# A change to a kernel

A Trainium2 kernel in raw Bass. Each change is traced through the code before it is run; then its result is given, and at the end why.

## The inputs

From the reference program:

~~~python
kernel_name = 'mk_metaformer_d1_conv_nhwc256_08bf8b'
~~~

The reference program's inputs, by name, type and shape:

~~~text
x: float32 [8, 64, 64, 256]
L0_conv_mask_h: float32 [8, 64, 64]
L0_conv_mask_w: float32 [8, 64, 64]
L0_conv_Wq: float32 [256, 256]
L0_conv_bq: float32 [256]
L0_conv_Wk: float32 [256, 256]
L0_conv_bk: float32 [256]
L0_conv_Wv: float32 [256, 256]
L0_conv_bv: float32 [256]
L0_conv_Wlepe: float32 [5, 5, 1, 256]
L0_conv_blepe: float32 [256]
L0_conv_Wo: float32 [256, 256]
L0_conv_bo: float32 [256]
L0_ffn_gate_w: float32 [256, 8]
L0_ffn_gate_b: float32 [8]
L0_ffn_w1: float32 [8, 256, 1024]
L0_ffn_b1: float32 [8, 1024]
L0_ffn_w2: float32 [8, 1024, 256]
L0_ffn_b2: float32 [8, 256]
~~~

## The kernel

This version passes the check below. Parts that the changes do not touch are left out, as marked.

~~~python
import math
from contextlib import ExitStack
import numpy as np
import concourse.bass as bass
# ... lines 5 to 10 stand in the diff
AX_X = mybir.AxisListType.X
P = 128
HEADS = 8
KEY_DIM = 32
VCOLS = KEY_DIM + 1
LINES = 4
PAD = 2
# ... lines 18 to 23 stand in the diff
    def __init__(self, half, par, inside):
        self.half, self.par, self.inside = half, par, inside
    def plus(self, off):
        total = self.par + off
        return Step(self.half + total // 2, total % 2, self.inside)
# ... lines 29 to 38 left out
        for par in range(2):
# ... lines 40 to 42 left out
def done(n):
    return n + (1 + CREDIT)
def freed(n, buffers):
    return n + (1 + CREDIT - buffers)
def metaformer_kernel(nc, x, mask_h, mask_w, wqT, bq, wkT, bk, wvT, bv, wlepe, blepe, woT, bo,
                      gate_w, gate_b, w1, b1, w2, b2, out):
    IMGS, H, W, C = x.shape
    E, _, F = w1.shape
    TOK = IMGS * H * W
    IMG_TOK = H * W
    KC = C // P
    DC = P // HEADS
    STEPS = H // LINES
    ST = LINES * W
    TT = ST // P
    CAP = math.ceil(1.25 * TOK / E)
    CHUNKS = CAP // CHUNK
    SLOTS = E * CAP
    FB = F // P
    CT = CHUNK // P
    PW = W + 2 * PAD
# ... lines 64 to 141 stand in the diff
        rp = sb("rp", [P, RT, E])
        r_eq = sb("r_eq", [P, RT, E])
        r_cum = sb("r_cum", [P, RT, E])
        r_oh = sb("r_oh", [P, E, RT])
        r_pos = sb("r_pos", [P, E, RT])
        r_big = sb("r_big", [P, E, RT])
        r_mx = sb("r_mx", [P, RT])
        r_sum = sb("r_sum", [P, RT])
        r_slot = sb("r_slot", [P, RT])
        r_slot_i = sb("r_slot_i", [P, RT], I32)
        r_tok = sb("r_tok", [P, RT])
        r_pair = sb("r_pair", [P, RT, 2], I32)
        r_reset = sb("r_reset", [P, E, RT])
        r_run = sb("r_run", [P, E])
# ... lines 156 to 161 stand in the diff
        ps_o = ps_t[:, :].rearrange("p (t n) -> p t n", t=TT)[:, :, 0:VROW].rearrange(
            "p t (n d) -> p t n d", n=HEADS)
        consts = sem("consts_loaded")
        made = sem("constants_made")
        bk_scaled = sem("bk_scaled")
        x_load = [sem(f"x_load{n}") for n in range(2)]
        qk_stored = [sem(f"qk_stored{n}") for n in range(2)]
        v1_stored = [sem(f"v1_stored{n}") for n in range(2)]
        v_load = [sem(f"v_load{n}") for n in range(2)]
        xr_load = [sem(f"xr_load{n}") for n in range(2)]
        x2_stored = [sem(f"x2_stored{n}") for n in range(2)]
        lg_stored = [sem(f"lg_stored{n}") for n in range(2)]
        stat1, eps1, rstd1, xn_ready = sem("stat1"), sem("eps1"), sem("rstd1"), sem("xn_ready")
        xT_ready, xnT_sb_ready = sem("xT_ready"), sem("xnT_sb_ready")
        q_ready, k_ready, v_ready = sem("q_ready"), sem("k_ready"), sem("v_ready")
        q_sb, k_sb, v_sb = sem("q_sb"), sem("k_sb"), sem("v_sb")
        vT_ready, vT_sb = sem("vT_ready"), sem("vT_sb")
        conv_done = sem("conv_done")
        chain = sem("vector_chain")
        s_ready, sub_done = sem("s_ready"), sem("sub_done")
        e_ready, eT_ready, eT_sb = sem("e_ready"), sem("eT_ready"), sem("eT_sb")
        o_ready, o_sb = sem("o_ready"), sem("o_sb")
        staged, xb_ready = sem("staged"), sem("xb_ready")
        oT_ready, oT_done, y_ready, x2_ready = sem("oT_ready"), sem("oT_done"), sem("y_ready"), sem("x2_ready")
        stat2, eps2, rstd2, hn_ready = sem("stat2"), sem("eps2"), sem("rstd2"), sem("hn_ready")
        hT_ready, hT_done, g_ready, lg_ready = sem("hT_ready"), sem("hT_done"), sem("g_ready"), sem("lg_ready")
        passed = sem("passed")
        table_cleared = sem("table_cleared")
# ... lines 190 to 198 stand in the diff
        fT_ready, fT_done, h_ready, relu_done, f_ready, y_taken, yo_ready = (
            sem(n) for n in ("fT_ready", "fT_done", "h_ready", "relu_done", "f_ready", "y_taken", "yo_ready"))
# ... lines 201 to 210 stand in the diff
            return b * (STEPS // 2) + s.half
        def tokens_rows(dram, b, s):
            return dram[bass.ds(b * IMG_TOK + s.index * ST, ST), :].rearrange("(t p) c -> p t c", p=P)
        def tokens_cols(dram, b, s, s2):
            img = dram[bass.ds(b * IMG_TOK, IMG_TOK), :].rearrange("(h w) c -> h w c", w=W)
            cols = img[:, bass.ds(s.index * LINES, LINES), :].rearrange("h (t s2) c -> h t s2 c", s2=2)
            return cols[:, :, s2, :]
        @block.sync
        def _(sp):
            for dst, src in ((wq_sb, wqT), (wk_sb, wkT), (wv_sb, wvT), (wo_sb, woT), (gw_sb, gate_w)):
                sp.dma_start(dst[:, :, :], src.rearrange("(c p) n -> p c n", p=P)).then_inc(consts, 16)
# ... lines 222 to 224 left out
            for dst, src in ((bv_sb, bv), (bo_sb, bo), (gb_sb, gate_b)):
                sp.dma_start(dst[:, :], src.partition_broadcast(P)).then_inc(consts, 16)
            sp.dma_start(wl_sb[:, :, :], wlepe.rearrange("(c p) k -> p c k", p=P)).then_inc(consts, 16)
# ... lines 228 to 238 left out
            with sp.Fori(0, IMGS) as b:
                def phase1(s):
# ... lines 241 to 245 left out
                    if q.valid(STEPS):
                        if not q.inside and q.index == 0:
                            sp.wait_ge(staged, b * (2 * STEPS) + CREDIT)
                        cols = bass.ds(q.index * ST, ST)
# ... lines 250 to 263 left out
                def phase2(s):
# ... lines 265 to 276 left out
                    if q.valid(STEPS):
                        sp.wait_ge(x2_ready, done(st_of(b, q)))
# ... lines 279 to 283 left out
                    if q.valid(STEPS):
                        sp.wait_ge(lg_ready, done(st_of(b, q)))
# ... lines 286 to 288 left out
                run_steps(sp, -1, STEPS + 2, LO, HI, phase2, settle)
                for n in range(2):
                    sp.wait_ge(lg_stored[n], b * (16 * STEPS) + (16 * STEPS + 32))
                    settle(sp)
                sp.dma_start(rl[:, :, :], lg_t[bass.ds(b * IMG_TOK, IMG_TOK), :].rearrange(
# ... lines 294 to 334 stand in the diff
        @block.tensor
        def _(pe):
            for s_ in (xT_ready, q_ready, k_ready, v_ready, vT_ready, s_ready, eT_ready, o_ready,
                       oT_ready, y_ready, hT_ready, g_ready, fT_ready, f_ready):
                pe.sem_inc(s_, CREDIT)
            pe.sem_inc(h_ready, CREDIT)
            pe.wait_ge(consts, 16 * CONST_DMAS)
            pe.wait_ge(made, 5)
            def scores(g, par):
                pe.wait_ge(sub_done, freed(g, 1))
                for c in range(KC):
                    for r in range(LINES):
                        for a in range(4):
                            i, e = a // 2, a % 2
                            rows = slice(32 * a, 32 * a + 32)
# ... lines 350 to 355 left out
            def weights_T(g):
                pe.wait_ge(e_ready, done(g))
                pe.wait_ge(o_sb, freed(g, 1))
                for k in range(8):
                    ic, rp_ = k // 2, k % 2
                    src = ex_sb[:, LINES * ic + 2 * rp_:LINES * ic + 2 * rp_ + 2, :].rearrange("p r k -> p (r k)")
                    last = nc.tensor.transpose(ps_t[:, P * k:P * k + P], src, ident[:, :])
                last.then_inc(eT_ready, 1)
            def values(g, par):
                pe.wait_ge(eT_sb, done(g))
                settle(pe)
                for t in range(TT):
                    for c in range(KC):
                        for i in range(2):
                            for e in range(2):
                                for r in range(2):
                                    n = 4 * c + 2 * i + e
                                    rows = slice(64 * r, 64 * r + 64)
# ... lines 374 to 377 left out
            with pe.Fori(0, IMGS) as b:
# ... lines 379 to 424 left out
                def phase2(s):
# ... lines 426 to 459 left out
                    if q3.valid(STEPS):
                        pe.wait_ge(hT_done, done(st_of(b, q3)))
                        pe.wait_ge(lg_ready, freed(st_of(b, q3), 1))
# ... lines 463 to 468 left out
                pe.wait_ge(lg_ready, done(b * STEPS + (STEPS - 1)))
                pe.wait_ge(r_chain, b * R_CHAIN + R_TOTALS)
                nc.tensor.matmul(ps_p[0][:, 0:E], upper[:, :], r_tot[:, :], start=True, stop=True)
                nc.tensor.matmul(ps_p[1][:, 0:E], ones[:, :], r_tot[:, :], start=True, stop=True).then_inc(r_pe, 1)
                pe.wait_ge(r_chain, (b + 1) * R_CHAIN)
            def transposes(n):
                pe.wait_ge(fn_ready, done(n))
                pe.wait_ge(fT_done, freed(n, 1))
                for c in range(KC):
                    for i in range(CT):
# ... lines 479 to 511 stand in the diff
            act.wait_ge(bk_scaled, 1)
            def exps(g):
                act.wait_ge(sub_done, done(g))
                act.wait_ge(eT_ready, freed(g, 1))
                nc.scalar.activation(ex_sb[:, :, :], sc_sb[:, :, :], ACT.Exp).then_inc(e_ready, 1)
            def take_weights_T(g):
                act.wait_ge(eT_ready, done(g))
                act.wait_ge(o_ready, freed(g, 1))
                nc.scalar.activation(exT_sb[:, :, :].rearrange("p k q -> p (k q)"), ps_t[:, :], ACT.Copy
                                     ).then_inc(eT_sb, 1)
            with act.Fori(0, IMGS) as b:
                act.wait_ge(conv_done, b + 1)
                def phase1(s):
# ... lines 525 to 527 left out
                    if s.valid(STEPS):
                        act.wait_ge(vT_ready, done(st_of(b, s)))
                        rows = bass.ds(s.index * LINES + PAD, LINES)
# ... lines 531 to 542 left out
                    if q.valid(STEPS):
# ... lines 544 to 554 left out
                        last.then_inc(k_sb, 1)
                run_steps(act, -1, STEPS, LO, HI, phase1, settle)
                def phase2(s):
# ... lines 558 to 561 left out
                    if q.valid(STEPS):
                        act.wait_ge(hT_ready, done(st_of(b, q)))
                        act.wait_ge(g_ready, freed(st_of(b, q), 1))
                        nc.scalar.activation(hT_sb[:, :, :].rearrange("p c t -> p (c t)"), ps_p[2][:, :], ACT.Copy
                                             ).then_inc(hT_done, 1)
                    if s.valid(STEPS):
                        exps(g)
                run_steps(act, 0, STEPS + 2, LO, HI, phase2, settle)
                act.wait_ge(r_chain, b * R_CHAIN + 2)
                nc.scalar.activation(rp[:, :, :], rl[:, :, :], ACT.Exp).then_inc(r_exp, 1)
# ... lines 572 to 599 stand in the diff
            nc.vector.memset(r_reset[:, :, 1:RT], 1.0)
            nc.vector.memset(r_reset[:, :, 0], 0.0)
            nc.vector.memset(r_cum[:, :, 0], 0.0)
            nc.vector.memset(v_st[:, :, :, :, :], 1.0)
            nc.vector.memset(v1_st[:, :, :, :, :], 1.0)
            nc.vector.memset(v_pad[:, :, :, :], 0.0).then_inc(made, 1)
            dve.wait_ge(consts, 16 * CONST_DMAS)
            nc.vector.tensor_scalar(bk_sb[:, :], bk_sb[:, :], SCALING, None, ALU.mult).then_inc(bk_scaled, 1)
            dve.wait_ge(made, 5)
            dve.wait_ge(r_ready, 5)
            dve.wait_ge(table_cleared, 16 * CLEAR_DMAS)
            links = [0]
            def linked():
                links[0] += 1
                return links[0]
            def chain_restarts():
                if links[0]:
                    dve.wait_ge(chain, links[0])
                    dve.sem_clear(chain)
                links[0] = 0
# ... lines 620 to 646 left out
            def convolution(c, window, out_view, first, count):
                at = [first, 0]
                def taps(k):
                    for tap in range(at[0], min(at[0] + k, first + count)):
                        src = v_pad[:, c, window(tap // 5, tap % 5)[0], window(tap // 5, tap % 5)[1]]
# ... lines 652 to 661 left out
            def no_taps(k):
                pass
            def stats(src, sp_, tiles, out_sem, taps):
                for t in range(tiles):
                    last = nc.vector.bn_stats(stat[:, sp_, t, :], src[:, t, :])
                last.then_inc(chain, 1)
                counted = linked()
                taps(1)
                dve.wait_ge(chain, counted)
                for t in range(tiles):
                    last = nc.vector.bn_aggr(mv[:, sp_, t, :], stat[:, sp_, t, :])
                last.then_inc(out_sem, 1)
            def centred(dst, src, sp_, tiles, ready):
                for t in range(tiles):
                    last = nc.vector.tensor_scalar(dst[:, t, :], src[:, t, :], mv[:, sp_, t, 0:1],
                                                   rstd[:, sp_, t:t + 1], ALU.subtract, ALU.mult)
                last.then_inc(ready, 1)
            def route(b):
                count = [0]
                def link(ins):
                    count[0] += 1
                    ins.then_inc(r_chain, 1)
                    dve.wait_ge(r_chain, b * R_CHAIN + count[0])
# ... lines 685 to 727 left out
            with dve.Fori(0, IMGS) as b:
# ... lines 729 to 769 left out
                def phase2(s):
# ... lines 771 to 782 left out
                    if q.valid(STEPS):
                        dve.wait_ge(oT_ready, done(n))
                        cols = slice(q.index * LINES, q.index * LINES + LINES)
# ... lines 786 to 796 left out
                    if q.valid(STEPS):
# ... lines 798 to 800 left out
                        nc.vector.tensor_tensor(x2_st[:, q.par].rearrange("p t c -> p (t c)"), ps_p[1][:, :],
                                                x_r[:, q.par].rearrange("p t c -> p (t c)"), ALU.add
                                                ).then_inc(x2_ready, 1)
                        taps(1)
                        dve.wait_ge(x2_ready, done(n))
# ... lines 806 to 808 left out
                    if q.valid(STEPS):
                        dve.wait_ge(g_ready, done(n - 1))
                        dve.wait_ge(lg_stored[q.par], half_of(b, q) * 32 + 32)
                        nc.vector.tensor_tensor(
                            lg_st[:, q.par], ps_p[3][:, 0:TT * E].rearrange("p (t e) -> p t e", t=TT),
                            gb_sb[:, :].unsqueeze(1).broadcast_to([P, TT, E]), ALU.add).then_inc(lg_ready, 1)
                    q = s.plus(-2)
                    if q.valid(STEPS):
                        dve.wait_ge(rstd2, n + 1)
                        centred(hn[:, q.par], x2_st[:, q.par], 1, TT, hn_ready)
                    taps(TAPS)
                    chain_restarts()
                    if s.index == 2 * PAIRS - 2:
                        dve.sem_inc(conv_done, 1)
# ... lines 823 to 873 stand in the diff
                           ).then_inc(r_ready, 1)
            pool.wait_ge(made, 3)
            nc.gpsimd.affine_select(out=ident[:, :], in_=ident[:, :], compare_op=ALU.not_equal, fill=1.0,
                                    base=0, pattern=[[-1, P]], channel_multiplier=1).then_inc(made, 1)
            nc.gpsimd.affine_select(out=upper[:, :], in_=ones[:, :], compare_op=ALU.is_gt, fill=0.0,
                                    base=0, pattern=[[1, P]], channel_multiplier=-1).then_inc(made, 1)
            nc.gpsimd.iota(r_slot_i[:, :], pattern=[[1, RT]], base=0, channel_multiplier=RT).then_inc(r_ready, 1)
            nc.gpsimd.iota(tok_g[:, 0, 0:CT, 0:2], pattern=[[CAP, E]], base=0, channel_multiplier=0
                           ).then_inc(r_ready, 1)
            pool.wait_ge(r_ready, 3)
# ... lines 884 to 890 stand in the diff
                               r_pair[:, 0:k, :]).then_inc(table_cleared, 16)
            pool.wait_ge(table_cleared, 16 * CLEAR_DMAS)
            pool.wait_ge(consts, 16 * CONST_DMAS)
            def inverse_deviation(k, tiles, seen, n, eps, eps_sem, out_sem):
                pool.wait_ge(seen, done(n))
                settle(pool)
# ... lines 897 to 901 left out
            with pool.Fori(0, IMGS) as b:
# ... lines 903 to 910 left out
                def phase2(s):
                    q = s.plus(1)
                    if q.valid(STEPS):
                        pool.wait_ge(s_ready, freed(b * (2 * STEPS) + (q.index + STEPS), 2))
                        settle(pool)
                        cols = bass.ds(q.index * LINES, LINES)
# ... lines 917 to 932 left out
                for t in range(RT):
                    nc.gpsimd.indirect_dma_start(
                        out=slot_t, out_offset=bass.IndirectOffsetOnAxis(ap=r_slot_i[:, t:t + 1], axis=0),
                        in_=r_pair[:, t, :], in_offset=None, bounds_check=SLOTS - 1, oob_is_err=False
                    ).then_inc(r_scattered, 16)
                pool.wait_ge(r_scattered, b * (16 * RT) + 16 * RT)
                pool.sem_inc(r_free, 1)
# ... lines 940 to 989 stand in the diff
           L0_conv_bv, L0_conv_Wlepe, L0_conv_blepe, L0_conv_Wo, L0_conv_bo, L0_ffn_gate_w, L0_ffn_gate_b,
           L0_ffn_w1, L0_ffn_b1, L0_ffn_w2, L0_ffn_b2):
    import concourse.bacc as bacc
    from concourse.bass_utils import run_bass_kernel_spmd
    def rows(a):
# ... lines 995 to 1023 left out
~~~

## The check

Each version is built for the chip and then run in the instruction-level simulator with its race detector on. The run must end, and the outputs must be finite and agree with the reference within bounds. A version can fail by a data race, a semaphore race, a deadlock, NaN or inf, wrong values, a read of memory that it has not written, or a refusal by the build. The simulator fills memory that was never written with NaN and refuses most reads of bytes that still belong to an earlier tile. The race detector takes semaphore waits and drains, with what follows from them, as order. Queue order serves between TensorE's matmuls and transposes, except in the row-tile case below; on another engine it does not order a compute instruction's write after an earlier compute instruction's read, whatever the distance. It also counts as data races, when nothing orders them, two engines on one PSUM bank and 32-partition quadrant, reads included; two matmuls from different row tiles of one tiling mode into one bank and quadrant; and two Pool instructions in which different Q7 cores both read or both write the same 16 partitions, the cores being counted from each operand's start partition. A wait on an engine's compute instruction covers its earlier compute instructions. Most reads of SBUF or PSUM bytes last written under another tensor's name are refused, padding included.

## Change 1, to the kernel above

~~~diff
--- before.py
+++ after.py
@@ -5,6 +5,7 @@
 from concourse import mybir
 from concourse.alu_op_type import AluOpType as ALU
 F32 = mybir.dt.float32
+F32R = mybir.dt.float32r
 I32 = mybir.dt.int32
 U32 = mybir.dt.uint32
 ACT = mybir.ActivationFunctionType
@@ -18,6 +19,7 @@
 TAPS = 25
 CREDIT = 2
 CHUNK = 512
+RING = 4
 FLT_MAX = 3.4028234663852886e38
 NO_TOKEN = 1 << 20
 class Step:
@@ -64,78 +66,26 @@
     VROW = HEADS * VCOLS
     RT = IMG_TOK // P
     SCALING = float(KEY_DIM) ** -0.5
-    assert H == W == 64 and C == 256 and CAP % (2 * CHUNK) == 0 and E % 2 == 0
+    assert H == W == 64 and C == 256 and CAP % CHUNK == 0 and 2 * CHUNKS % RING == 0 and E % 2 == 0
     LO, HI = 4, 12
     x_t = x.rearrange("b h w c -> (b h w) c")
     out_t = out.rearrange("b h w c -> (b h w) c")
     v1_t = nc.dram_tensor("v1_rows", [TOK, VROW], F32).ap()
     x2_t = nc.dram_tensor("x2_rows", [TOK, C], F32).ap()
     lg_t = nc.dram_tensor("gate_logits", [TOK, E], F32).ap()
-    slot_t = nc.dram_tensor("slot_table", [SLOTS + 2 * CHUNK, 2], I32).ap()
+    slot_t = nc.dram_tensor("slot_table", [SLOTS + RING * CHUNK, 2], I32).ap()
     with ExitStack() as ctx:
         def sb(name, shape, dt=F32):
             return ctx.enter_context(nc.sbuf_tensor(name, shape, dt))
         def sem(name):
             return ctx.enter_context(nc.semaphore(name))
-        q_img = sb("q_img", [P, KC, IMG_TOK])
-        k_img = sb("k_img", [P, KC, IMG_TOK])
-        v_pad = sb("v_pad", [P, KC, H + 2 * PAD, PW])
-        lepe = sb("lepe", [P, KC, H, W])
-        q_st = sb("q_st", [P, 2, KC, ST])
-        k_st = sb("k_st", [P, 2, KC, ST])
-        v_st = sb("v_st", [P, 2, TT, VCOLS, HEADS])
-        sc_sb = sb("sc_sb", [P, 4 * LINES, 64])
-        ex_sb = sb("ex_sb", [P, 4 * LINES, 64])
-        exT_sb = sb("exT_sb", [P, 8, P])
-        mx_sb = sb("mx_sb", [P, 16])
-        rec_sb = sb("rec_sb", [P, 16])
-        v1_st = sb("v1_st", [P, 2, TT, VCOLS, HEADS])
-        x_in = sb("x_in", [P, 2, TT, C])
-        xn = sb("xn", [P, 2, TT, C])
-        xnT = sb("xnT", [P, KC, ST])
-        oT_sb = sb("oT_sb", [P, KC, ST])
-        o2 = sb("o2", [P, 2, TT, C])
-        x_r, hn = x_in, xn
-        x2_st = sb("x2_st", [P, 2, TT, C])
-        hT_sb = sb("hT_sb", [P, KC, ST])
-        lg_st = sb("lg_st", [P, 2, TT, E])
-        masks = sb("masks", [P, 2, 4, 64])
-        wq_sb, wk_sb, wv_sb, wo_sb = (sb(n, [P, KC, C]) for n in ("wq_sb", "wk_sb", "wv_sb", "wo_sb"))
-        gw_sb = sb("gw_sb", [P, KC, E])
-        gb_sb = sb("gb_sb", [P, E])
-        bq_sb = sb("bq_sb", [P, KC])
-        bk_sb = sb("bk_sb", [P, KC])
-        bv_sb = sb("bv_sb", [P, C])
-        bo_sb = sb("bo_sb", [P, C])
-        wl_sb = sb("wl_sb", [P, KC, TAPS])
-        bl_sb = sb("bl_sb", [P, KC])
         ident = sb("ident", [P, P])
-        upper = sb("upper", [P, P])
-        ones = sb("ones", [P, P])
         stat = sb("stat", [P, 2, 4, 6])
         mv = sb("mv", [P, 2, 4, 2])
         veps = sb("veps", [P, 2, 4])
         rstd = sb("rstd", [P, 2, 4])
         half = sb("half", [P, 4])
-        q_flat = q_img[:, :, :].rearrange("p c t -> p (c t)")
-        k_flat = k_img[:, :, :].rearrange("p c t -> p (c t)")
-        W1N, W2N = KC * F, FB * C
-        w1_sb = [(q_flat, k_flat)[h][:, 0:W1N].rearrange("p (c f) -> p c f", c=KC) for h in range(2)]
-        w2_sb = [(q_flat, k_flat)[h][:, W1N:W1N + W2N].rearrange("p (c f) -> p c f", c=FB) for h in range(2)]
-        b1_sb = [(q_flat, k_flat)[h][:, W1N + W2N:W1N + W2N + FB] for h in range(2)]
-        b2_sb = [(q_flat, k_flat)[h][:, W1N + W2N + FB:W1N + W2N + FB + C] for h in range(2)]
-        l_flat = lepe[:, :, :, :].rearrange("p c h w -> p (c h w)")
-        hm_sb = l_flat[:, 0:FB * CHUNK].rearrange("p (f t) -> p f t", f=FB)
-        fT_sb = l_flat[:, FB * CHUNK:FB * CHUNK + KC * CHUNK].rearrange("p (c t) -> p c t", c=KC)
-        v_flat = v_pad[:, :, :, :].rearrange("p c h w -> p (c h w)")
-        CN = CT * C
-        xg = [v_flat[:, n * CN:(n + 1) * CN].rearrange("p (i c) -> p i c", i=CT) for n in range(2)]
-        fn = v_flat[:, 2 * CN:3 * CN].rearrange("p (i c) -> p i c", i=CT)
-        y_sb = v_flat[:, 3 * CN:4 * CN].rearrange("p (i c) -> p i c", i=CT)
-        r_sb = v_flat[:, 4 * CN:5 * CN].rearrange("p (i c) -> p i c", i=CT)
-        m_sb = v_flat[:, 5 * CN:6 * CN].rearrange("p (i c) -> p i c", i=CT)
-        yo = [v_flat[:, (6 + n) * CN:(7 + n) * CN].rearrange("p (i c) -> p i c", i=CT) for n in range(2)]
-        tok_g = sb("tok_g", [P, 2, CT, 2], I32)
+        tok_g = sb("tok_g", [P, RING, CT, 2], I32)
         tok_s = sb("tok_s", [P, 2, CT], I32)
         prob_s = sb("prob_s", [P, 2, CT])
         rl = sb("rl", [P, RT, E])
@@ -156,6 +106,55 @@
         r_tot = sb("r_tot", [P, E])
         r_base = sb("r_base", [P, E])
         r_first = sb("r_first", [P, E])
+        with ExitStack() as attention:
+            def sba(name, shape, dt=F32):
+                return attention.enter_context(nc.sbuf_tensor(name, shape, dt))
+            q_img = sba("q_img", [P, KC, IMG_TOK])
+            k_img = sba("k_img", [P, KC, IMG_TOK])
+            v_pad = sba("v_pad", [P, KC, H + 2 * PAD, PW])
+            lepe = sba("lepe", [P, KC, H, W])
+            q_st = sba("q_st", [P, 2, KC, ST])
+            k_st = sba("k_st", [P, 2, KC, ST])
+            v_st = sba("v_st", [P, 2, TT, VCOLS, HEADS])
+            sc_sb = sba("sc_sb", [P, 4 * LINES, 64])
+            ex_sb = sba("ex_sb", [P, 4 * LINES, 64])
+            exT_sb = sba("exT_sb", [P, 8, P])
+            mx_sb = sba("mx_sb", [P, 16])
+            rec_sb = sba("rec_sb", [P, 16])
+            v1_st = sba("v1_st", [P, 2, TT, VCOLS, HEADS])
+            x_in = sba("x_in", [P, 2, TT, C])
+            xn = sba("xn", [P, 2, TT, C])
+            xnT = sba("xnT", [P, KC, ST])
+            oT_sb = sba("oT_sb", [P, KC, ST])
+            o2 = sba("o2", [P, 2, TT, C])
+            x_r, hn = x_in, xn
+            x2_st = sba("x2_st", [P, 2, TT, C])
+            hT_sb = sba("hT_sb", [P, KC, ST])
+            lg_st = sba("lg_st", [P, 2, TT, E])
+            masks = sba("masks", [P, 2, 4, 64])
+            wq_sb, wk_sb, wv_sb, wo_sb = (sba(n, [P, KC, C]) for n in ("wq_sb", "wk_sb", "wv_sb", "wo_sb"))
+            gw_sb = sba("gw_sb", [P, KC, E])
+            gb_sb = sba("gb_sb", [P, E])
+            bq_sb = sba("bq_sb", [P, KC])
+            bk_sb = sba("bk_sb", [P, KC])
+            bv_sb = sba("bv_sb", [P, C])
+            bo_sb = sba("bo_sb", [P, C])
+            wl_sb = sba("wl_sb", [P, KC, TAPS])
+            bl_sb = sba("bl_sb", [P, KC])
+            upper = sba("upper", [P, P])
+            ones = sba("ones", [P, P])
+        w1_raw, w2_raw = sb("w1_raw", [P, KC, F]), sb("w2_raw", [P, FB, C])
+        w1_hl = [[sb(f"w1_{part}{n}", [P, KC, F], F32R) for part in ("high", "low")] for n in range(2)]
+        w2_hl = [[sb(f"w2_{part}{n}", [P, FB, C], F32R) for part in ("high", "low")] for n in range(2)]
+        b1_sb = [sb(f"b1_{n}", [P, FB]) for n in range(2)]
+        b2_sb = [sb(f"b2_{n}", [P, C]) for n in range(2)]
+        xg = [sb(f"xg{n}", [P, CT, C]) for n in range(RING)]
+        fn = sb("fn", [P, CT, C])
+        fT_high, fT_low = sb("fT_high", [P, KC, CHUNK], F32R), sb("fT_low", [P, KC, CHUNK], F32R)
+        h_raw = sb("h_raw", [P, FB, CHUNK])
+        h_high, h_low = sb("h_high", [P, FB, CHUNK], F32R), sb("h_low", [P, FB, CHUNK], F32R)
+        y_sb, r_sb, m_sb = (sb(n, [P, CT, C]) for n in ("y_sb", "r_sb", "m_sb"))
+        yo = [sb(f"yo{n}", [P, CT, C]) for n in range(2)]
         ps_s = ctx.enter_context(nc.psum_tensor("ps_s", [P, 2, 512], F32))
         ps_t = ctx.enter_context(nc.psum_tensor("ps_t", [P, 1024], F32))
         ps_p = [ctx.enter_context(nc.psum_tensor(f"ps_p{n}", [P, 512], F32)) for n in range(4)]
@@ -190,9 +189,12 @@
         r_free = sem("r_free")
         rl_load, r_chain, r_exp, r_pe, r_ready, r_scattered = (
             sem(n) for n in ("rl_load", "r_chain", "r_exp", "r_pe", "r_ready", "r_scattered"))
-        w_load = [sem(f"w_load{n}") for n in range(2)]
-        tok_load = [sem(f"tok_load{n}") for n in range(2)]
-        gathered = [sem(f"gathered{n}") for n in range(2)]
+        attention_over, xg_cleared = sem("attention_over"), sem("xg_cleared")
+        w_load, w_high_done, w_split = sem("w_load"), sem("w_high_done"), sem("w_split")
+        b_load = [sem(f"b_load{n}") for n in range(2)]
+        tok_load = [sem(f"tok_load{n}") for n in range(RING)]
+        gathered = [sem(f"gathered{n}") for n in range(RING)]
+        fT_high_done, h_high_done, h_low_done = sem("fT_high_done"), sem("h_high_done"), sem("h_low_done")
         scattered = [sem(f"scattered{n}") for n in range(2)]
         f_aggr, f_eps, f_rstd, fn_ready = (sem(n) for n in ("f_aggr", "f_eps", "f_rstd", "fn_ready"))
         tok_taken, yo_free = sem("tok_taken"), sem("yo_free")
@@ -201,10 +203,22 @@
         CONST_DMAS = 5 + 3 + 3 + 1 + 8
         R_TOTALS = 7 + (E - 1) + 3
         R_CHAIN = R_TOTALS + 12
-        CLEAR_DMAS = math.ceil((SLOTS + 2 * CHUNK) / P / RT)
+        CLEAR_DMAS = math.ceil((SLOTS + RING * CHUNK) / P / RT)
         block = ctx.enter_context(nc.Block())
         def settle(eng):
             eng.sem_inc(passed, 1)
+        def expert_chunks(eng, pair, epar, emit):
+            base = pair * (2 * CHUNKS // RING)
+            first, end = epar * CHUNKS, (epar + 1) * CHUNKS
+            turn, turns_end = -(-first // RING), end // RING
+            for c in range(first, turn * RING):
+                emit(base + c // RING, c % RING)
+            settle(eng)
+            with eng.Fori(turn, turns_end) as h:
+                for ring in range(RING):
+                    emit(base + h, ring)
+            for c in range(turns_end * RING, end):
+                emit(base + c // RING, c % RING)
         def st_of(b, s):
             return b * STEPS + s.index
         def half_of(b, s):
@@ -294,41 +308,45 @@
                     "(p t) e -> p t e", t=RT)).then_inc(rl_load, 16)
             w1_rows = w1.rearrange("e d f -> (e d) f")
             w2_rows = w2.rearrange("e f d -> (e f) d")
-            def weights(e, par):
-                for dst, src in ((w1_sb[par], w1_rows[bass.ds(e * C, C), :]),
-                                 (w2_sb[par], w2_rows[bass.ds(e * F, F), :])):
-                    sp.dma_start(dst, src.rearrange("(c p) n -> p c n", p=P)).then_inc(w_load[par], 16)
-                sp.dma_start(b1_sb[par], b1[:, bass.ds(e * FB, FB)]).then_inc(w_load[par], 16)
-                sp.dma_start(b2_sb[par], b2[bass.ds(e, 1), :].rearrange("a c -> (a c)").partition_broadcast(P)
-                             ).then_inc(w_load[par], 16)
-            def tokens(slots, par):
-                sp.dma_start(tok_g[:, par, :, :], slot_t[slots, :].rearrange("(p i) c -> p i c", i=CT)
-                             ).then_inc(tok_load[par], 16)
-            sp.wait_ge(r_free, IMGS + 1)
-            settle(sp)
-            for par in range(2):
-                tokens(slice(par * CHUNK, (par + 1) * CHUNK), par)
+            def weights(e):
+                for dst, src in ((w1_raw, w1_rows[bass.ds(e * C, C), :]), (w2_raw, w2_rows[bass.ds(e * F, F), :])):
+                    sp.dma_start(dst[:, :, :], src.rearrange("(c p) n -> p c n", p=P)).then_inc(w_load, 16)
+            def biases(e, par):
+                sp.dma_start(b1_sb[par][:, :], b1[:, bass.ds(e * FB, FB)]).then_inc(b_load[par], 16)
+                sp.dma_start(b2_sb[par][:, :], b2[bass.ds(e, 1), :].rearrange("a c -> (a c)").partition_broadcast(P)
+                             ).then_inc(b_load[par], 16)
+            def tokens(slots, ring):
+                sp.dma_start(tok_g[:, ring, :, :], slot_t[slots, :].rearrange("(p i) c -> p i c", i=CT)
+                             ).then_inc(tok_load[ring], 16)
+            def tokens_of_expert(pair, epar):
+                def load(h, ring):
+                    sp.wait_ge(tok_taken, done(h * RING + ring))
+                    settle(sp)
+                    tokens(bass.ds((h * RING + (ring + RING)) * CHUNK, CHUNK), ring)
+                expert_chunks(sp, pair, epar, load)
             sp.wait_ge(staged, 2 * IMGS * STEPS + CREDIT)
             settle(sp)
-            weights(0, 0)
-            weights(1, 1)
-            def tokens_of_expert(pair, epar):
-                with sp.Fori(0, CHUNKS // 2) as jj:
-                    for par in range(2):
-                        n = (pair * CHUNKS + (jj + epar * (CHUNKS // 2))) * 2 + par
-                        sp.wait_ge(tok_taken, done(n))
-                        settle(sp)
-                        tokens(bass.ds((n + 2) * CHUNK, CHUNK), par)
+            weights(0)
+            sp.wait_ge(attention_over, 1)
+            for ring in range(RING):
+                tokens(slice(ring * CHUNK, (ring + 1) * CHUNK), ring)
+            for par in range(2):
+                biases(par, par)
+            sp.wait_ge(w_split, 1)
+            weights(1)
             with sp.Fori(0, E // 2 - 1) as pair:
                 for epar in range(2):
+                    sp.wait_ge(w_split, pair * 2 + (epar + 2))
+                    settle(sp)
+                    weights(pair * 2 + (epar + 2))
                     tokens_of_expert(pair, epar)
                     sp.wait_ge(y_taken, pair * (2 * CHUNKS) + ((epar + 1) * CHUNKS + CREDIT))
                     settle(sp)
-                    weights(pair * 2 + (epar + 2), epar)
+                    biases(pair * 2 + (epar + 2), epar)
             for epar in range(2):
                 tokens_of_expert(E // 2 - 1, epar)
-            for par in range(2):
-                sp.wait_ge(tok_load[par], 16 * (E * CHUNKS // 2 + 1))
+            for ring in range(RING):
+                sp.wait_ge(tok_load[ring], 16 * (E * CHUNKS // RING + 1))
             for n in range(2):
                 sp.wait_ge(x2_stored[n], 32 * IMGS * STEPS + 64)
                 sp.wait_ge(scattered[n], 16 * CT * (E * CHUNKS // 2))
@@ -479,33 +497,43 @@
                         last = nc.tensor.transpose(ps_p[c][:, P * i:P * i + P], fn[:, i, P * c:P * c + P],
                                                    ident[:, :])
                 last.then_inc(fT_ready, 1)
+            def products(psum, terms):
+                passes = [(a[i], b[j]) for i, j in ((0, 0), (1, 0), (0, 1)) for a, b in terms]
+                for k, (a, b) in enumerate(passes):
+                    last = nc.tensor.matmul(psum, a, b, start=(k == 0), stop=(k == len(passes) - 1))
+                return last
             transposes(0)
             with pe.Fori(0, E // 2) as pair:
                 for par in range(2):
-                    pe.wait_ge(w_load[par], pair * 64 + 64)
+                    pe.wait_ge(w_split, pair * 2 + (par + 1))
                     settle(pe)
                     with pe.Fori(0, CHUNKS) as j:
                         n = pair * (2 * CHUNKS) + (j + par * CHUNKS)
                         pe.wait_ge(fT_done, done(n))
                         for f in range(FB):
                             pe.wait_ge(relu_done, n * FB + (f + 1))
-                            for c in range(KC):
-                                last = nc.tensor.matmul(ps_s[:, f % 2, :], w1_sb[par][:, c, P * f:P * f + P],
-                                                        fT_sb[:, c, :], start=(c == 0), stop=(c == KC - 1))
-                            last.then_inc(h_ready, 1)
+                            cols = slice(P * f, P * f + P)
+                            products(ps_s[:, f % 2, :],
+                                     [([w[:, c, cols] for w in w1_hl[par]], (fT_high[:, c, :], fT_low[:, c, :]))
+                                      for c in range(KC)]).then_inc(h_ready, 1)
                         pe.wait_ge(y_taken, freed(n, 1))
                         for i in range(CT):
                             if i == 2:
                                 transposes(n + 1)
+                            rows = slice(P * i, P * i + P)
+                            k = 0
                             for f in range(FB):
                                 if i == 0:
-                                    pe.wait_ge(relu_done, n * FB + (f + 1 + CREDIT))
-                                last = nc.tensor.matmul(ps_t[:, C * i:C * i + C], hm_sb[:, f, P * i:P * i + P],
-                                                        w2_sb[par][:, f, :], start=(f == 0), stop=(f == FB - 1))
+                                    pe.wait_ge(h_low_done, n * FB + (f + 1 + CREDIT))
+                                for x_, w_ in ((h_high, 0), (h_high, 1), (h_low, 0)):
+                                    last = nc.tensor.matmul(ps_t[:, C * i:C * i + C], x_[:, f, rows],
+                                                            w2_hl[par][w_][:, f, :], start=(k == 0),
+                                                            stop=(k == 3 * FB - 1))
+                                    k += 1
                         last.then_inc(f_ready, 1)
         @block.scalar
         def _(act):
-            for s_ in (xnT_sb_ready, q_sb, k_sb, vT_sb, e_ready, eT_sb, hT_done, fT_done, relu_done):
+            for s_ in (xnT_sb_ready, q_sb, k_sb, vT_sb, e_ready, eT_sb, hT_done, fT_high_done, relu_done):
                 act.sem_inc(s_, CREDIT)
             act.wait_ge(consts, 16 * CONST_DMAS)
             act.wait_ge(made, 5)
@@ -572,28 +600,54 @@
             def take_fT(n):
                 act.wait_ge(fT_ready, done(n))
                 for c in range(KC):
-                    last = nc.scalar.activation(fT_sb[:, c, :], ps_p[c][:, :], ACT.Copy)
-                last.then_inc(fT_done, 1)
+                    last = nc.scalar.activation(fT_high[:, c, :], ps_p[c][:, :], ACT.Copy)
+                last.then_inc(fT_high_done, 1)
+            def split_weights(e, par):
+                act.wait_ge(w_load, e * 32 + 32)
+                settle(act)
+                for c in range(KC):
+                    nc.scalar.activation(w1_hl[par][0][:, c, :], w1_raw[:, c, :], ACT.Copy).then_inc(w_high_done, 1)
+                for c in range(0, FB, FB // 2):
+                    nc.scalar.activation(w2_hl[par][0][:, c:c + FB // 2, :], w2_raw[:, c:c + FB // 2, :], ACT.Copy
+                                         ).then_inc(w_high_done, 1)
+            def hidden_of_expert(pair, par):
+                act.wait_ge(b_load[par], pair * 32 + 32)
+                settle(act)
+                with act.Fori(0, CHUNKS) as j:
+                    n = pair * (2 * CHUNKS) + (j + par * CHUNKS)
+                    act.wait_ge(f_ready, freed(n, 1))
+                    for f in range(FB + 1):
+                        if f < FB:
+                            act.wait_ge(h_ready, n * FB + (f + 1 + CREDIT))
+                            nc.scalar.activation(h_raw[:, f, :], ps_s[:, f % 2, :], ACT.Relu,
+                                                 bias=b1_sb[par][:, f:f + 1]).then_inc(relu_done, 1)
+                        if f > 0:
+                            act.wait_ge(relu_done, n * FB + (f + CREDIT))
+                            nc.scalar.activation(h_high[:, f - 1, :], h_raw[:, f - 1, :], ACT.Copy
+                                                 ).then_inc(h_high_done, 1)
+                    take_fT(n + 1)
+            split_weights(0, 0)
+            act.wait_ge(attention_over, 1)
             take_fT(0)
-            with act.Fori(0, E // 2) as pair:
+            with act.Fori(0, E // 2 - 1) as pair:
                 for par in range(2):
-                    act.wait_ge(w_load[par], pair * 64 + 64)
-                    settle(act)
-                    with act.Fori(0, CHUNKS) as j:
-                        n = pair * (2 * CHUNKS) + (j + par * CHUNKS)
-                        act.wait_ge(f_ready, freed(n, 1))
-                        for f in range(FB):
-                            act.wait_ge(h_ready, n * FB + (f + 1 + CREDIT))
-                            nc.scalar.activation(hm_sb[:, f, :], ps_s[:, f % 2, :], ACT.Relu,
-                                                 bias=b1_sb[par][:, f:f + 1]).then_inc(relu_done, 1)
-                        take_fT(n + 1)
+                    act.wait_ge(f_ready, pair * (2 * CHUNKS) + (par * CHUNKS + CREDIT))
+                    split_weights(pair * 2 + (par + 1), 1 - par)
+                    hidden_of_expert(pair, par)
+            pair = E // 2 - 1
+            act.wait_ge(f_ready, pair * (2 * CHUNKS) + CREDIT)
+            split_weights(E - 1, 1)
+            for par in range(2):
+                hidden_of_expert(pair, par)
         @block.vector
         def _(dve):
             nc.disable_value_cache = True
             for s_ in (stat1, xn_ready, v_sb, sub_done, o_sb,
-                       oT_done, x2_ready, stat2, hn_ready, lg_ready, fn_ready, y_taken, yo_ready, tok_taken):
+                       oT_done, x2_ready, stat2, hn_ready, lg_ready, fn_ready, y_taken, tok_taken,
+                       fT_done, h_low_done):
                 dve.sem_inc(s_, CREDIT)
             dve.sem_inc(conv_done, 1)
+            dve.sem_inc(yo_ready, CREDIT - 1)
             nc.vector.memset(ones[:, :], 1.0).then_inc(made, 1)
             nc.vector.memset(r_run[:, :], 0.0)
             nc.vector.memset(half[:, :], -0.5)
@@ -823,51 +877,95 @@
                 for s in range(-1, STEPS + 3):
                     phase2(Step(s // 2, s % 2, False))
                 route(b)
-            def prepare(n, par):
-                dve.wait_ge(gathered[par], n[1] * (16 * CT) + 16 * CT)
-                n = n[0]
-                stats(xg[par], 0, CT, f_aggr, no_taps)
-                dve.wait_ge(f_rstd, n + 1)
-                dve.wait_ge(fT_ready, freed(n, 1))
-                centred(fn, xg[par], 0, CT, fn_ready)
-            prepare((0, 0), 0)
+            def stats_of(h, ring):
+                dve.wait_ge(gathered[ring], h * (16 * CT) + 16 * CT)
+                settle(dve)
+                stats(xg[ring], 0, CT, f_aggr, no_taps)
+            def low_fT(n):
+                dve.wait_ge(fT_high_done, done(n))
+                for c in range(KC):
+                    last = nc.vector.tensor_tensor(fT_low[:, c, :], ps_p[c][:, :], fT_high[:, c, :].bitcast(F32),
+                                                   ALU.subtract)
+                last.then_inc(fT_done, 1)
+            def low_weights(e, par):
+                k = 0
+                for (high, low), raw, step in ((w1_hl[par], w1_raw, 1), (w2_hl[par], w2_raw, FB // 2)):
+                    for c in range(0, raw.shape[1], step):
+                        k += 1
+                        dve.wait_ge(w_high_done, e * 4 + k)
+                        last = nc.vector.tensor_tensor(low[:, c:c + step, :], raw[:, c:c + step, :],
+                                                       high[:, c:c + step, :].bitcast(F32), ALU.subtract)
+                last.then_inc(w_split, 1)
+            def finish(n, par, ring):
+                prob = prob_s[:, par].unsqueeze(2).broadcast_to([P, CT, C])
+                def link(ins):
+                    ins.then_inc(chain, 1)
+                    dve.wait_ge(chain, linked())
+                link(nc.vector.tensor_tensor(y_sb[:, :, :], y_sb[:, :, :], prob, ALU.mult))
+                link(nc.vector.tensor_scalar(r_sb[:, :, :], y_sb[:, :, :], -1e4, 1e4, ALU.max, ALU.min))
+                link(nc.vector.tensor_tensor(m_sb[:, :, :], y_sb[:, :, :], y_sb[:, :, :], ALU.is_equal))
+                link(nc.vector.tensor_tensor(r_sb[:, :, :], r_sb[:, :, :], m_sb[:, :, :], ALU.mult))
+                link(nc.vector.tensor_scalar(m_sb[:, :, :], y_sb[:, :, :], 0.0, 0.0, ALU.mult, ALU.is_equal))
+                link(nc.vector.copy_predicated(r_sb[:, :, :], m_sb[:, :, :].bitcast(U32), y_sb[:, :, :]))
+                nc.vector.tensor_tensor(yo[par][:, :, :], r_sb[:, :, :], xg[ring][:, :, :], ALU.add
+                                        ).then_inc(yo_ready, 1)
+            def chunk(n, h, ring, epar):
+                def low_hidden(first, count):
+                    for f in range(first, first + count):
+                        dve.wait_ge(h_high_done, f + 1)
+                        if f == FB - 1:
+                            dve.sem_clear(h_high_done)
+                        nc.vector.tensor_tensor(h_low[:, f, :], h_raw[:, f, :], h_high[:, f, :].bitcast(F32),
+                                                ALU.subtract).then_inc(h_low_done, 1)
+                nxt = (ring + 1) % RING
+                stats_of(h + (ring + 1) // RING, nxt)
+                low_hidden(0, FB)
+                dve.wait_ge(f_rstd, n + 2)
+                centred(fn, xg[nxt], 0, CT, fn_ready)
+                finish(n - 1, (ring + 1) % 2, (ring + RING - 1) % RING)
+                low_fT(n + 1)
+                dve.wait_ge(yo_free, n + CREDIT)
+                nc.vector.tensor_copy(tok_s[:, ring % 2], tok_g[:, ring, :, 0])
+                nc.vector.tensor_copy(prob_s[:, ring % 2].unsqueeze(2), tok_g[:, ring, :, 1:2].bitcast(F32)
+                                      ).then_inc(tok_taken, 1)
+                dve.wait_ge(f_ready, done(n))
+                nc.vector.tensor_tensor(
+                    y_sb[:, :, :], ps_t[:, :].rearrange("p (i c) -> p i c", i=CT),
+                    b2_sb[epar][:, :].unsqueeze(1).broadcast_to([P, CT, C]), ALU.add).then_inc(y_taken, 1)
+                chain_restarts()
+                dve.wait_ge(tok_taken, done(n))
+                dve.wait_ge(y_taken, done(n))
+                settle(dve)
+            low_weights(0, 0)
+            dve.wait_ge(attention_over, 1)
+            nc.vector.memset(y_sb[:, :, :], 0.0).then_inc(chain, 1)
+            linked()
+            nc.vector.memset(prob_s[:, :, :], 0.0).then_inc(chain, 1)
+            linked()
             chain_restarts()
-            with dve.Fori(0, E // 2) as pair:
+            stats_of(0, 0)
+            dve.wait_ge(f_rstd, 1)
+            centred(fn, xg[0], 0, CT, fn_ready)
+            low_fT(0)
+            chain_restarts()
+            def chunks_of_expert(pair, epar):
+                dve.wait_ge(b_load[epar], pair * 32 + 32)
+                settle(dve)
+                expert_chunks(dve, pair, epar, lambda h, ring: chunk(h * RING + ring, h, ring, epar))
+            with dve.Fori(0, E // 2 - 1) as pair:
                 for epar in range(2):
-                    dve.wait_ge(w_load[epar], pair * 64 + 64)
-                    settle(dve)
-                    with dve.Fori(0, CHUNKS // 2) as jj:
-                        for par in range(2):
-                            h = pair * CHUNKS + (jj + epar * (CHUNKS // 2))
-                            n = h * 2 + par
-                            prepare((n + 1, h + par), 1 - par)
-                            dve.wait_ge(yo_free, freed(n, 2))
-                            nc.vector.tensor_copy(tok_s[:, par], tok_g[:, par, :, 0])
-                            nc.vector.tensor_copy(prob_s[:, par].unsqueeze(2), tok_g[:, par, :, 1:2].bitcast(F32)
-                                                  ).then_inc(tok_taken, 1)
-                            dve.wait_ge(f_ready, done(n))
-                            nc.vector.tensor_tensor(
-                                y_sb, ps_t[:, :].rearrange("p (i c) -> p i c", i=CT),
-                                b2_sb[epar].unsqueeze(1).broadcast_to([P, CT, C]), ALU.add).then_inc(y_taken, 1)
-                            dve.wait_ge(y_taken, done(n))
-                            dve.wait_ge(tok_taken, done(n))
-                            prob = prob_s[:, par].unsqueeze(2).broadcast_to([P, CT, C])
-                            def link(ins):
-                                ins.then_inc(chain, 1)
-                                dve.wait_ge(chain, linked())
-                            link(nc.vector.tensor_tensor(y_sb, y_sb, prob, ALU.mult))
-                            link(nc.vector.tensor_scalar(r_sb, y_sb, -1e4, 1e4, ALU.max, ALU.min))
-                            link(nc.vector.tensor_tensor(m_sb, y_sb, y_sb, ALU.is_equal))
-                            link(nc.vector.tensor_tensor(r_sb, r_sb, m_sb, ALU.mult))
-                            link(nc.vector.tensor_scalar(m_sb, y_sb, 0.0, 0.0, ALU.mult, ALU.is_equal))
-                            settle(dve)
-                            link(nc.vector.copy_predicated(r_sb, m_sb.bitcast(U32), y_sb))
-                            nc.vector.tensor_tensor(yo[par], r_sb, xg[par], ALU.add).then_inc(yo_ready, 1)
-                            chain_restarts()
+                    low_weights(pair * 2 + (epar + 1), 1 - epar)
+                    chunks_of_expert(pair, epar)
+            low_weights(E - 1, 1)
+            for epar in range(2):
+                chunks_of_expert(E // 2 - 1, epar)
+            finish(E * CHUNKS - 1, 1, RING - 1)
+            stats_of(E * CHUNKS // RING, 1)
+            chain_restarts()
         @block.gpsimd
         def _(pool):
             pool.sem_inc(staged, CREDIT)
-            pool.sem_inc(yo_free, CREDIT)
+            pool.sem_inc(yo_free, CREDIT + 1)
             pool.sem_inc(r_free, 1)
             nc.gpsimd.memset(ident[:, :], 0.0).then_inc(made, 1)
             nc.gpsimd.iota(r_pair[:, :, :], pattern=[[0, 2 * RT]], base=NO_TOKEN, channel_multiplier=0
@@ -884,7 +982,7 @@
             nc.gpsimd.tensor_copy(r_tok[:, :], r_slot_i[:, :]).then_inc(r_ready, 1)
             nc.gpsimd.tensor_copy(r_first[:, :], tok_g[:, 0, 0:CT, 0:2].rearrange("p a b -> p (a b)")
                                   ).then_inc(r_ready, 1)
-            rows = (SLOTS + 2 * CHUNK) // P
+            rows = (SLOTS + RING * CHUNK) // P
             for top in range(0, rows, RT):
                 k = min(RT, rows - top)
                 pool.dma_start(slot_t[P * top:P * (top + k), :].rearrange("(p k) c -> p k c", p=P),
@@ -940,50 +1038,45 @@
             for n in range(2):
                 pool.wait_ge(x2_stored[n], 32 * IMGS * STEPS + 64)
                 settle(pool)
-            def gather(h, par):
-                pool.wait_ge(tok_load[par], h * 16 + 16)
+            pool.sem_inc(attention_over, 1)
+            def gather(h, ring):
+                pool.wait_ge(tok_load[ring], h * 16 + 16)
                 settle(pool)
                 for i in range(CT):
                     nc.gpsimd.indirect_dma_start(
-                        out=xg[par][:, i, :], out_offset=None, in_=x2_t,
-                        in_offset=bass.IndirectOffsetOnAxis(ap=tok_g[:, par, i, 0:1], axis=0),
-                        bounds_check=TOK - 1, oob_is_err=False).then_inc(gathered[par], 16)
-            def scatter(h, par):
-                for i in range(CT):
-                    nc.gpsimd.indirect_dma_start(
-                        out=out_t, out_offset=bass.IndirectOffsetOnAxis(ap=tok_s[:, par, i:i + 1], axis=0),
-                        in_=yo[par][:, i, :], in_offset=None, bounds_check=TOK - 1, oob_is_err=False
-                    ).then_inc(scattered[par], 16)
-            def scatter_landed(h, par):
-                pool.wait_ge(scattered[par], h * (16 * CT) + 16 * CT)
-                pool.sem_inc(yo_free, 1)
+                        out=xg[ring][:, i, :], out_offset=None, in_=x2_t,
+                        in_offset=bass.IndirectOffsetOnAxis(ap=tok_g[:, ring, i, 0:1], axis=0),
+                        bounds_check=TOK - 1, oob_is_err=False).then_inc(gathered[ring], 16)
             def inverse_deviations(n):
                 pool.wait_ge(f_aggr, n + 1)
                 settle(pool)
                 nc.gpsimd.tensor_scalar(veps[:, 0, :], mv[:, 0, :, 1], 1e-5, None, ALU.add).then_inc(f_eps, 1)
                 pool.wait_ge(f_eps, n + 1)
                 nc.gpsimd.tensor_tensor(rstd[:, 0, :], veps[:, 0, :], half[:, :], ALU.pow).then_inc(f_rstd, 1)
-            for par in range(2):
-                gather(0, par)
+            for ring in range(RING):
+                nc.gpsimd.memset(xg[ring][:, :, :], 0.0).then_inc(xg_cleared, 1)
+            pool.wait_ge(xg_cleared, RING)
+            for ring in range(RING):
+                gather(0, ring)
             for n in range(2):
                 inverse_deviations(n)
-            def turn(h, par):
-                pool.wait_ge(yo_ready, done(h * 2 + par))
-                settle(pool)
-                gather(h + 1, par)
-                scatter(h, par)
-            with pool.Fori(0, E * CHUNKS // 2 - 1) as h:
-                for par in range(2):
-                    turn(h, par)
-                    inverse_deviations(h * 2 + (par + 2))
-                    scatter_landed(h, par)
-            h = E * CHUNKS // 2 - 1
-            turn(h, 0)
-            inverse_deviations(2 * h + 2)
-            scatter_landed(h, 0)
-            pool.wait_ge(yo_ready, done(h * 2 + 1))
-            scatter(h, 1)
-            scatter_landed(h, 1)
+            with pool.Fori(0, E * CHUNKS // RING) as h:
+                for ring in range(RING):
+                    n = h * RING + ring
+                    par = ring % 2
+                    inverse_deviations(n + 2)
+                    pool.wait_ge(yo_ready, done(n))
+                    settle(pool)
+                    gather(h + 1, ring)
+                    for i in range(CT):
+                        nc.gpsimd.indirect_dma_start(
+                            out=out_t, out_offset=bass.IndirectOffsetOnAxis(ap=tok_s[:, par, i:i + 1], axis=0),
+                            in_=yo[par][:, i, :], in_offset=None, bounds_check=TOK - 1, oob_is_err=False
+                        ).then_inc(scattered[par], 16)
+                    pool.wait_ge(scattered[par], h * (2 * 16 * CT) + (ring // 2 + 1) * (16 * CT))
+                    pool.sem_inc(yo_free, 1)
+            for ring in range(RING):
+                pool.wait_ge(gathered[ring], (E * CHUNKS // RING + 1) * (16 * CT))
 _INS = ["x", "mask_h", "mask_w", "wqT", "bq", "wkT", "bk", "wvT", "bv", "wlepe", "blepe", "woT", "bo",
         "gate_w", "gate_b", "w1", "b1", "w2", "b2"]
 def kernel(x, L0_conv_mask_h, L0_conv_mask_w, L0_conv_Wq, L0_conv_bq, L0_conv_Wk, L0_conv_bk, L0_conv_Wv,
~~~

### Trace

**Step 1. The diff in order.**
- Constants: `F32R`, `RING = 4`. The assert now needs `2 * CHUNKS % RING == 0`. `slot_t` grows to `SLOTS + RING * CHUNK` rows.
- SBUF: attention tensors move into an inner `ExitStack`. FFN tensors with their own names take those bytes afterwards: raw weights, high/low weights, `xg` x4, `fn`, `fT_*`, `h_*`, `y_sb`, `r_sb`, `m_sb`, `yo`. `tok_g` gets four slots.
- Semaphores: `attention_over`, `xg_cleared`, `w_load` (single), `w_high_done`, `w_split`, `b_load`, four each of `tok_load` and `gathered`, `fT_high_done`, `h_high_done`, `h_low_done`.
- `expert_chunks` walks chunks in turns of four.
- SP: weights early, then tokens and biases after `attention_over`.
- PE: three-product matmuls in fp32r.
- ACT: high parts, relu to `h_raw`, weight splitting.
- DVE: low parts; `finish(n - 1)` is delayed into chunk n; new credits.
- Pool: `xg` memsets, four gathers ahead, new turn loop and final waits.

**Step 2. Space and overlay.** The old views bound `W1N + W2N + FB + C` by 8192 words, so F is at most 896 or so if that bound is strict: F = 1024 gives 4096 + 8 + 256, which fits, while F = 2048 gives over 8192. Take F = 1024 as the largest power of two. The new set is 16 KiB raw, 64 KiB split weights, 2 KiB biases, 16 `xg`, 4 `fn`, 8 `fT`, 48 `h`, 12 for y/r/m and 8 `yo`, about 178 KiB. The persistent tensors depend on E; at E = 8 they come to about 12 KiB. That is below the roughly 208 KiB usable. (The "896 or so" above is wrong; 1024 fits.)

**Step 3. Are bytes written before attention ends still in use?** `weights(0)` waits `staged >= 2*IMGS*STEPS + CREDIT`, which Pool reaches with its last copies out of `q_img` and `k_img`. From the `q_img` start, raw weights take 0 to 16 KiB, `w1_hl` 16 to 48, and `w2_hl[0]` 48 to 64. All of expert 0's bytes stay inside `q_img` plus `k_img` (64 KiB). `split_weights(0, 0)` waits `w_load >= 32` and `low_weights(0, 0)` waits `w_high_done` 1 to 4, so both follow. Everything else waits for `attention_over`, which Pool raises after `r_scattered` and `x2_stored`. `r_scattered` follows DVE's route, which follows `r_exp` and `r_pe`. Closed.

**Step 4. Weight pipeline.** SP loads 0, waits `w_split` 1, loads 1, waits 2, loads 2. Raw bytes are overwritten only after DVE's split, and DVE waited for each ACT copy. For expert 1, ACT waits `f_ready >= 2`, the credit. For expert 2 it waits `CHUNKS + 2`, all of expert 0, the last reader of `w1_hl[0]`. The last loop trip splits E-2, then E-1 is split outside. PE waits `w_split >= 2*pair + par + 1`. No cycle: DVE splits e+1 before the chunks of e, and that needs only PE's chunks through e-1, whose centring and `fT` DVE already gave.

**Step 5. `fn` and `fT`.** The removed `dve.wait_ge(fT_ready, freed(n, 1))` guarded the rewrite of `fn`. In chunk n, `centred` comes after `low_hidden`, whose `h_high_done` follows `h_ready` of chunk n, and PE issued those matmuls after `transposes(n)`. `take_fT(n+1)` waits for PE's `transposes(n+1)`, after the first-layer matmuls of n, so `fT_high` is free. `low_fT` follows ACT's `fT_high_done`, so two engines never share `ps_p`. PE's next transpose waits for `fT_done`.

**Step 6. Hidden parts.** `h_high_done` is cleared after reaching FB. Can ACT raise it for chunk n+1 first? That needs `h_ready`, which needs `fT_done` from `low_fT(n+1)`, issued after the clear. `h_low` is rewritten after `f_ready` done(n-1), waited in chunk n-1. `h_high` is protected by ACT's `f_ready` wait.

**Step 7. Output counts.** `yo_ready` starts at 1. `finish(-1)` makes 2 and `finish(m)` makes m+3, the value of `done(m)` on Pool. `yo_free` starts at 3; turn m makes m+4. Chunk n waits n+2, so scatter n-2 has landed before `tok_s[n%2]` is rewritten. `finish(n-1)` is covered for `yo` by chunk n-1's wait of n+1, i.e. scatter n-3. The counts agree, and no hang appears here.

**Step 8. The first trip of `finish`.** Chunk 0 calls `finish(n - 1, (ring + 1) % 2, (ring + RING - 1) % RING)`, that is `finish(-1, 1, 3)`. `y_sb` and `prob_s` were zeroed and waited through `chain`. The final instruction is `tensor_tensor(yo[par], r_sb, xg[ring], ALU.add)`, reading `xg[3]`. Who wrote `xg[3]`, and did DVE wait for it?

Pool memsets `xg[3]`, waits `xg_cleared`, then runs `gather(0, 0..3)`. The last issues indirect DMAs writing `xg[3]` and raising `gathered[3]`, and only afterwards does Pool compute `inverse_deviations(0)` and `(1)`. DVE's waits up to this read are `attention_over`, `gathered[0] >= 64`, `f_rstd >= 1`, `fT_high_done`, `b_load[0]`, `gathered[1] >= 64`, `h_high_done` 1..FB, `f_rstd >= 2` and `chain` values.

**Step 9. Does any of those imply `gathered[3]`?** `f_rstd` is raised by Pool compute after the gather was issued; issue is not completion, and the Trainium skill page "DMA: Bandwidth & Descriptors" gives only the completion semaphore as the order, two DMAs of one queue included. So `gathered[1]` does not cover gather 3. ACT and PE wait on no `gathered`. DVE's first `gathered[3]` wait is `stats_of(h, 3)` in chunk 2. Pool waits it only at the end. Nothing orders DVE's read of `xg[3]` with the DMA's write. The value is discarded, since `yo[1]` is rewritten by `finish(1)` before its first scatter, so the numbers would survive; the accesses still overlap unordered.

**Step 10. Steady trips.** For n = 1, `finish(0, 0, 0)` reads `xg[0]`, waited before the loop. For n = 5, `xg[0]` was waited in chunk 3, and its refill waits for `yo_ready` after the read. Only the dummy trip is exposed. `mv` rewrites follow waits on later DVE instructions. Final `finish(N-1)` reads `xg[3]`, waited in chunk N-2.

**Step 11. Operands.** `low_fT` has one PSUM input; `h_high.bitcast(F32)` is 4-byte; the fp32r operands are written as `F32R`. Three products of a high/low split leave a small error. With E = 8 and CHUNKS = 10 no `Fori` range is empty.

**Step 12. Weighing.** The one fault found is the unguarded read of `xg[3]` by `finish(-1)` in chunk 0 against the gather into it, present on every schedule for an order-based detector. The forecast is a data race.

Verdict before the run: it fails with a data race (chance of passing: 11 in 100).

### Result

The version failed with a data race.

~~~text
RaceCondition: Single-core race (core 0)
READ(xg3) without proper synchronization with prior op WRITE(xg3) that updates gathered3 to 16, but this READ only waited on gathered3 >= 0. The prior op is SDMA packets on SWDGE queue 0 (qPoolDynamic) engines 0,1,2,3,4,5,6,7,8,9,10,11,12,13,14,15 (#279 on engine 0).
Prior Instruction I-11668 :  PL DMACopy out=[dt.float32@xg3_set:[[1024, 128], [1, 256]]] in=[dt.float32@x2_rows_set:[[256, 32768], [1, 256]], dt.int32@tok_g_set+24:[[32, 128], [1, 1]], R[Pool_val_32767_11666]] queue=qPoolDynamic mode=Copy oob_is_err=False cce_op=AluOpType.bypass single_packet=False ant_dge_precooked=False  update:S[gathered3]+=16
Current Instruction I-8414 : DVE TensorTensor wait:S[vector_chain]>=7 out=[dt.float32@yo1_set:[[1024, 128], [1, 1024]]] in=[dt.float32@r_sb_set:[[1024, 128], [1, 1024]], dt.float32@xg3_set:[[1024, 128], [1, 1024]]] op=AluOpType.add  update:S[yo_ready]++1
~~~

## Trying a fix

Steps 8 and 9 found this. The DVE add into `yo1` that reads `xg3` is the dummy `finish(-1, 1, 3)`, and the prior write is `gather(0, 3)`. A wait for all `16 * CT` counts of `gathered[3]` repairs it; once, ahead of the loop, suffices.

~~~diff
--- before.py
+++ after.py
@@ -948,4 +948,5 @@
             centred(fn, xg[0], 0, CT, fn_ready)
             low_fT(0)
+            dve.wait_ge(gathered[RING - 1], 16 * CT)
             chain_restarts()
             def chunks_of_expert(pair, epar):
~~~

The first filling of `xg[3]` now lands before any chunk runs. Pool issues that gather before `f_rstd` rises, so the wait adds no cycle. The second gather into slot 3 needs `yo_ready` from `finish(3)`, ordered after this wait, so the count cannot race. No bytes are added. The remaining risk is a second fault hidden in the weight overlay, the cleared `h_high_done`, or the accuracy of the split products; the counts traced there agree. Chance of passing: 73 in 100.

The patched version passed the check.

The run confirms that the added wait cures the fault in the check; the patched version was not run on a chip. The forecast says "before any chunk runs", but only DVE's chunks are held: `low_fT(0)` raises `fT_done` first, so PE may start chunk 0. A wait ahead of the add in `finish` would also serve, though repeated each trip.

## Why change 1 failed

The full completion count orders a DMA before its reader, by the check's rules and the Trainium skill's page "DMA: Bandwidth & Descriptors", and here DVE had waited for none of `gathered[3]`. Before the change, the output steps ran for chunk n itself, after `prepare` had waited for `gathered` of that buffer.

By the code, a chip's output would not be harmed: `yo[1]` from the dummy trip is rewritten by `finish(1)` before the first scatter from it, which needs `yo_ready >= 4` (chip: not run).

The trace in hindsight. Steps 8 and 9 decided it: they looked for a wait on `gathered[3]` ahead of the dummy read and found none. The list in step 8 is incomplete: after `attention_over` DVE also waits for `w_high_done` 5 to 8 in `low_weights(1, 1)`. ACT raises that count without waiting on any `gathered`, so the verdict stands.

Step 2 has a false number, "F is at most 896 or so", which it withdraws itself. The old bound 4F + F/128 + 256 <= 8192 allows F up to 1920 in multiples of 128. Its total of 178 KiB for F = 1024 recounts correctly. Its "about 12 KiB" for the persistent tensors at E = 8 is too high: the printed shapes come to about 10 KiB. Both totals fit, with F = 1024 and E = 8 as in the input list, so the space verdict stands. The build going through settles it.

The patched version, which differs by the one wait, settles for the simulator the space, the `h_high_done` clear, the credits of steps 3 to 7, and the operands of step 11.

To carry over. When a software pipeline gains a dummy first trip, check that every operand that trip reads, including those whose result is discarded, is ordered after any write to it that may be in flight. Where a DMA fills the operand, a wait for its full completion count, made by the reader or by an engine that the reader has since waited for, gives that order; that the DMA was issued does not.
